# A change to a kernel

A Trainium2 kernel in raw Bass. Each change is traced through the code before it is run; then its result is given, and at the end why.

## The inputs

From the reference program:

~~~python
kernel_name = 'mk_gnn_preln_d2_gnn_r32_c0e4cc'
~~~

The reference program's inputs, by name, type and shape:

~~~text
x: float32 [3125, 256]
src: int32 [53125]
dst: int32 [53125]
edge_type_16: int32 [53125]
L0_gnn_U: float32 [4, 256, 16]
L0_gnn_Dmat: float32 [256, 256]
L0_gnn_head_w: float32 [4]
L1_gnn_relvectors: float32 [16, 256]
L1_gnn_w_ih: float32 [768, 256]
L1_gnn_w_hh: float32 [768, 256]
L1_gnn_b_ih: float32 [768]
L1_gnn_b_hh: float32 [768]
~~~

## The kernel

This version passes the check below. Parts that the changes do not touch are left out, as marked.

~~~python
import concourse.bass as bass
from concourse import mybir
from contextlib import ExitStack
FRONT = 192
PAD_NODE = 1 << 20
WINDOW = 125
TILES = 18
BIG = 1.0e30
HALO_EDGES = 128
def gnn_kernel(nc, x, edges, U, Dmat, head_w, rel, w_ih, w_hh, b_ih, b_hh, out):
    fp32, int32, bf16 = mybir.dt.float32, mybir.dt.int32, mybir.dt.bfloat16
    ALU, ACT = mybir.AluOpType, mybir.ActivationFunctionType
    AXX = mybir.AxisListType.X
    N, D = x.shape
    K, _, R = U.shape
    KR = K * R
    RELS = rel.shape[0]
    G3 = w_ih.shape[0]
    W, C = WINDOW, TILES
    NW = N // W
    SPAN = C * 128
    EP = edges.shape[1]
    E = EP - FRONT - SPAN - 256
    EF = E // W
    CH = D // 128
# ... lines 26 to 28 left out
    PAIRS = NW // 2
    EPS, THRESH = 1e-5, 0.5 * 0.1
    assert N == NW * W and NW % 2 == 1 and BLOCKS <= NW and E == EF * W and C == CHUNKS[-1][1]
    ctx = ExitStack()
    with ctx:
        def sb(name, shape, dt=fp32):
            return ctx.enter_context(nc.sbuf_tensor(name, shape, dt))
        def sem(name):
            return ctx.enter_context(nc.semaphore(name))
        zu_table = nc.dram_tensor("zu_table", [N, KR], fp32, kind="Internal").ap()
        h2_table = nc.dram_tensor("h2_table", [N, D], fp32, kind="Internal").ap()
        logit_table = nc.dram_tensor("logit_table", [K, BLOCKS * SPAN], fp32, kind="Internal").ap()
# ... lines 41 to 48 stand in the diff
        kind_col = sb("kind_col", [128, NW, C])
        ident = sb("ident", [128, 128])
        iota_w = sb("iota_w", [128, 128])
        iota_p = sb("iota_p", [128, 1])
        win_first = sb("win_first", [128, NW])
# ... lines 54 to 65 stand in the diff
            v = SH[0:p, at:at + n]
            return v if dt == fp32 else v.bitcast(dt)
        rows_i = part(3 * C, 0, NW * 128, int32)
        rows_f = part(3 * C, NW * 128, NW * 128)
        at = 2 * NW * 128
        dcur = part(W, at, EF, int32)
# ... lines 72 to 83 left out
        setup = sb("setup", [128, 3536])
        def carve(region, p, sizes):
            at, views = 0, []
            for q, size in zip(p, sizes):
                n = size if isinstance(size, int) else size[0] * size[1]
                v = region[0:q, at:at + n]
# ... lines 90 to 97 stand in the diff
        rest = sb("rest", [W, 2, KR])
# ... lines 99 to 105 stand in the diff
        tdiff = sb("tdiff", [1, NW])
        bad = sb("bad", [1, 3])
        general = sb("general", [1, 1], int32)
        hw = sb("hw", [KR, K])
# ... lines 110 to 116 stand in the diff
        relT = sb("relT", [128, CH * RELS])
        brow = sb("brow", [1, 2, G3])
        bfull = sb("bfull", [1, 4 * D])
        halo_i = sb("halo_i", [K * C, 2, HALO], int32)
        cutf = sb("cutf", [K * C, 2, HALO])
        oh = sb("oh", [128, 2, C * W])
# ... lines 123 to 129 stand in the diff
        ohk = sb("ohk", [128, C * RELS])
# ... lines 131 to 138 left out
        aggT = sb("aggT", [KR, W])
# ... lines 140 to 142 left out
        tmp = sb("tmp", [W, D])
        h2s = sb("h2s", [W, 2, D])
        banks = [ctx.enter_context(nc.psum_tensor(f"bank{i}", [128, 512], fp32)) for i in range(8)]
        def ps(i, p, a, b):
            return banks[i][0:p, a:b]
        l_dst = sem("l_dst")
        l_x = [sem(f"l_x{i}") for i in range(5)]
        l_small = sem("l_small")
        l_rows = sem("l_rows")
        l_gru = sem("l_gru")
        l_bc = [sem(f"l_bc{h}") for h in range(2)]
        l_halo = [sem(f"l_halo{h}") for h in range(2)]
        l_h2 = [sem(f"l_h2{h}") for h in range(2)]
# ... lines 156 to 168 left out
        c_ident = sem("c_ident")
        v_half = sem("v_half")
        a_cnt = sem("a_cnt")
        c_const = sem("c_const")
        c_first = sem("c_first")
        v_chk = sem("v_chk")
# ... lines 175 to 178 left out
        p_tot = sem("p_tot")
        starts_ready = sem("starts_ready")
# ... lines 181 to 186 stand in the diff
        a_head = sem("a_head")
        v_bst = sem("v_bst")
        v_mv = sem("v_mv")
        a_rstd = sem("a_rstd")
        v_nmr = sem("v_nmr")
        a_hn = sem("a_hn")
        p_hT = sem("p_hT")
# ... lines 194 to 200 stand in the diff
        oht_made = sem("oht_made")
# ... lines 202 to 224 left out
        grad_made = sem("grad_made")
        x1_made = sem("x1_made")
# ... lines 227 to 267 left out
        any_red_kept = sem("any_red_kept")
# ... lines 269 to 275 stand in the diff
        block = ctx.enter_context(nc.Block())
        def flat(t3, t, n):
            f = t3.rearrange("p a b -> p (a b)") if len(t3.shape) == 3 else t3
            return f[:, bass.ds(t * n, n)]
        def windows(eng, body):
            with eng.Fori(0, PAIRS) as i:
# ... lines 282 to 287 stand in the diff
                step(2 * i + 1, i, 1, False, False)
                step(2 * i + 2, i + 1, 0, False, False)
            step(NW - 2, PAIRS - 1, 1, False, False)
            step(NW - 1, PAIRS, 0, False, True)
        def way(eng, windowed, by_blocks):
            eng.wait_ge(flag_ready, 1)
# ... lines 294 to 297 left out
            with eng.Else():
                by_blocks()
        @block.sync
        def _(sp):
            for off, to, loaded in ((0, dcur, l_dst), (1, dnext, l_next), (HALO_EDGES + 1, dfar, l_next)):
                sp.dma_start(to, edges[1, FRONT + off:FRONT + off + E].rearrange("(p f) -> p f", p=W)).then_inc(loaded, 16)
# ... lines 304 to 315 stand in the diff
                sp.dma_start(dst_bc[h], bass.AP(edges.tensor, one.offset, [[0, W], [1, SPAN]])).then_inc(l_bc[h], 16)
                hal = edges[1, bass.ds(first + FRONT - 129, (C - 1) * 128 + HALO)]
                sp.dma_start(halo_i[:, h, :], bass.AP(edges.tensor, hal.offset,
                                                      [[128, C], [0, K], [1, HALO]])).then_inc(l_halo[h], 16)
            for i in range(5):
# ... lines 321 to 331 stand in the diff
                sp.wait_ge(st_h2, 16 * (t + 1))
                sp.sem_inc(h2s_free, 1)
# ... lines 334 to 371 left out
            def by_blocks():
# ... lines 373 to 380 left out
                with sp.Fori(0, BLOCKS) as q:
# ... lines 382 to 384 left out
                    for k in range(K):
                        if k:
                            sp.wait_ge(any_row_used, q * K + k + FREE)
                        one = logit_table[k, bass.ds(q * SPAN, SPAN)]
                        sp.dma_start(any_row, bass.AP(logit_table.tensor, one.offset, [[0, W], [1, SPAN]])).then_inc(l_any_row, 16)
                sp.wait_ge(any_most_made, BLOCKS * K * NW + FREE)
                sp.dma_start(most_table.rearrange("(t p) k -> p t k", p=W), any_most[:, :, :]).then_inc(any_most_out, 16)
                with sp.Fori(0, PAIRS) as i:
                    store_h2(2 * i, 0)
# ... lines 394 to 399 stand in the diff
        def _(pool):
            nc.gpsimd.iota(win_first[:, :], pattern=[[W, NW]], base=0, channel_multiplier=0,
                           allow_small_or_imprecise_dtypes=True).then_inc(c_first, 1)
            nc.gpsimd.memset(ident[:, :], 0.0).then_inc(c_pool, 1)
            nc.gpsimd.iota(iota_w[:, :], pattern=[[1, 128]], base=0, channel_multiplier=0,
                           allow_small_or_imprecise_dtypes=True).then_inc(c_const, 1)
            nc.gpsimd.iota(iota_p[:, :], pattern=[[0, 1]], base=0, channel_multiplier=1,
                           allow_small_or_imprecise_dtypes=True).then_inc(c_const, 1)
            nc.gpsimd.iota(node_id[:, :], pattern=[[W, NW]], base=0, channel_multiplier=1,
# ... lines 409 to 415 stand in the diff
            nc.gpsimd.affine_select(out=head_rows[:, :], in_=head_rows[:, :], compare_op=ALU.is_ge, fill=0.0,
                                    base=R * KR, pattern=[[1, KR]], channel_multiplier=-R).then_inc(c_pool, 1)
            pool.wait_ge(c_pool, 3)
            nc.gpsimd.affine_select(out=head_rows[:, :], in_=head_rows[:, :], compare_op=ALU.is_ge, fill=0.0,
                                    base=-R * KR + R - 1, pattern=[[-1, KR]], channel_multiplier=R).then_inc(c_const, 1)
            nc.gpsimd.memset(relw[:, :], 0.0).then_inc(c_const, 1)
            nc.gpsimd.memset(L[:, :, :], -BIG).then_inc(c_const, 1)
            pool.wait_ge(c_pool, 1)
            nc.gpsimd.affine_select(out=ident[:, :], in_=ident[:, :], compare_op=ALU.not_equal, fill=1.0,
                                    base=0, pattern=[[-1, 128]], channel_multiplier=1).then_inc(c_ident, 1)
            def gather(t, i, h, table, to, width, done, layer):
# ... lines 427 to 433 left out
                pool.nop(nofuse=True)
                for c, (a, b) in enumerate(CHUNKS):
                    for j in range(a, b):
                        nc.gpsimd.indirect_dma_start(
                            out=to(h, j), out_offset=None, in_=table,
# ... lines 439 to 445 stand in the diff
                windows(pool, lambda t, i, h: gather(
                    t, i, h, h2_table, lambda h, j: hg[h][:, j, :], D, g_h, 1))
            def block_gather(q, n, index, table, to):
                nc.gpsimd.tensor_copy(sidx[:, n % 2, :], index[:, bass.ds(q * C, C)]).then_inc(any_idx, 1)
                def rows():
# ... lines 451 to 456 left out
            def by_blocks():
# ... lines 458 to 480 left out
                with pool.Fori(0, BLOCKS) as q:
                    pool.wait_ge(any_red_made, q * NW + FREE)
                    pool.nop(nofuse=True)
                    a = block_gather(q, 0, sources, h2_table, lambda j: hg[0][:, j, :])
# ... lines 485 to 495 stand in the diff
            for t in range(SPLIT):
                if t:
                    dve.wait_ge(v_cnt, t)
                nc.vector.tensor_scalar(junk[:, 0:EF], dcur, float(W * t), 0.0, ALU.is_lt, ALU.add,
                                        accum_out=cnt[:, t:t + 1]).then_inc(v_cnt, 1)
# ... lines 501 to 531 stand in the diff
            nc.vector.reduce_max(bad[:, 1:2], tdiff[:, :], axis=AXX).then_inc(v_chk, 1)
            dve.wait_ge(v_chk, 6)
# ... lines 534 to 549 stand in the diff
            nc.vector.reciprocal(hst[:, 4:5], hst[:, 3:4]).then_inc(v_head, 1)
            dve.wait_ge(v_head, 4)
            nc.vector.tensor_tensor(hst[:, 5:6], hst[:, 4:5], hst[:, 2:3], ALU.mult).then_inc(v_head, 1)
# ... lines 553 to 578 stand in the diff
                o = oh[:, h, :].rearrange("p (j w) -> p j w", j=C)
                nc.vector.scalar_tensor_tensor(o, in0, win_first[:, bass.ds(t, 1)], col, ALU.add,
                                               ALU.is_equal).then_inc((oh_made, oh2_made)[layer], 1)
            def target_one_hots(t, i, h):
                dve.wait_ge(l_bc[h], 16 * (i + 1))
                nc.vector.tensor_scalar(ohT, dst_bc[h], node_id[0:W, bass.ds(t, 1)], None, ALU.is_equal).then_inc(oht_made, 1)
# ... lines 585 to 652 left out
            def weigh(t, sums):
                nc.vector.tensor_scalar(den[KR:KR + K, 0, :], sums, 1e-16, None, ALU.add).then_inc(den_made, 1)
# ... lines 655 to 657 left out
                dve.wait_ge(agg_kept, t + 1)
# ... lines 659 to 668 stand in the diff
                dve.wait_ge(stat_made, t + 1)
                dve.nop(nofuse=True)
                nc.vector.bn_aggr(mvw[:, :], stat[:, :]).then_inc(var_made, 1)
            def shift(t):
                dve.wait_ge(ln_made, 2 * t + 2)
                nc.vector.scalar_tensor_tensor(rsw[:, 2:3], mvw[:, 0:1], -1.0, rsw[:, 1:2], ALU.mult, ALU.mult).then_inc(rsw_made, 1)
# ... lines 675 to 713 left out
            def by_blocks():
# ... lines 715 to 786 left out
                def finish(t, i, h):
                    weigh(t, any_agg[KR:KR + K, bass.ds(t * W, W)])
                    renew(t)
                    shift(t)
# ... lines 791 to 794 left out
                with dve.Fori(0, BLOCKS) as q:
                    dve.nop(nofuse=True)
                    with dve.Fori(0, NW) as t:
# ... lines 798 to 803 left out
                        dve.nop(nofuse=True)
                        for c in range(CH):
                            a = any_red[:, bass.ds(t * W + c * N, W)]
# ... lines 807 to 825 stand in the diff
                nc.scalar.activation(junk2, dcur, ACT.Sign, bias=half_below[:, t:t + 1], scale=-1.0,
# ... lines 827 to 838 stand in the diff
            act.wait_ge(a_rstd, 2)
            act.wait_ge(v_nmr, 1)
            def normalise(t, h):
                act.wait_ge(p_hT, t + 1)
# ... lines 843 to 868 stand in the diff
                to = (wihT, whhT)[n]
                nc.scalar.activation(to[:, c, half * G3 // 2:(half + 1) * G3 // 2], ps(6 + g % 2, 128, 0, G3 // 2),
                                     ACT.Copy).then_inc(a_wT, 1)
            act.wait_ge(p_relT, 1)
            nc.scalar.activation(relT[:, :], ps(5, 128, 0, CH * RELS), ACT.Copy).then_inc(a_relT, 1)
            act.wait_ge(p_relw, 1)
            nc.scalar.activation(relw[0:RELS, 0:2 * D], ps(6, RELS, 0, 2 * D), ACT.Copy).then_inc(a_relw, 1)
            nc.scalar.activation(relw[0:RELS, 2 * D:3 * D], ps(7, RELS, 0, D), ACT.Copy).then_inc(a_relw, 1)
            act.sem_inc(h2s_free, CREDIT)
            def cuts(t, h):
                act.wait_ge(cut_raw, t + 1)
                nc.scalar.activation(cutf[:, h, 1:HALO], cut[:, h, 1:HALO], ACT.Copy, scale=-BIG).then_inc(cut_made, 1)
# ... lines 881 to 886 stand in the diff
# ... lines 887 to 889 left out
# ... lines 890 to 895 stand in the diff
                nc.scalar.activation(aggraw[:, :], sums, ACT.Copy).then_inc(agg_kept, 1)
            def normalise_rows(t, h):
                act.wait_ge(var_made, t + 1)
                nc.scalar.activation(rsw[:, 0:1], mvw[:, 1:2], ACT.Ln, bias=eps_col[0:W, :]).then_inc(ln_made, 1)
                act.wait_ge(ln_made, 2 * t + 1)
                nc.scalar.activation(rsw[:, 1:2], rsw[:, 0:1], ACT.Exp, scale=-0.5).then_inc(ln_made, 1)
# ... lines 902 to 904 left out
                nc.scalar.activation(h2s[:, h, :], flat(xs[:, :, :], t, D), ACT.Relu, bias=rsw[:, 2:3],
                                     scale=rsw[:, 1:2]).then_inc(h2_made, 1)
            def gru(t, i, h):
                update(t, h, [ps(c, 128, 0, W) for c in range(CH)])
            def update(t, h, sums):
# ... lines 910 to 914 left out
                for c in range(CH):
                    nc.scalar.activation(redT[:, c * W:(c + 1) * W], sums[c], ACT.Copy).then_inc(red_kept, 1)
# ... lines 917 to 920 left out
# ... lines 921 to 926 stand in the diff
                windows(act, gru)
            def by_blocks():
                with act.Fori(0, BLOCKS) as q:
                    act.wait_ge(any_dif, 2 * q + 2)
                    nc.scalar.activation(V[:, :, KR:KR + K].rearrange("p j k -> p k j"),
# ... lines 932 to 968 stand in the diff
                    last = tr(ps(h, 128, c * W, (c + 1) * W), hn[:, h, c * 128:(c + 1) * 128], ident[0:W, 0:W])
                last.then_inc(p_hT, 1)
            def project(t, h, ahead=True):
# ... lines 972 to 980 stand in the diff
            with pe.Fori(0, PAIRS) as i:
# ... lines 982 to 993 stand in the diff
# ... lines 994 to 996 left out
                for m in range(WC // 2):
                    last = tr(ps(6 + g % 2, 128, m * 128, (m + 1) * 128),
                              wrow[:, n * WC + half * WC // 2 + m, c * 128:(c + 1) * 128], ident[:, :])
# ... lines 1000 to 1011 left out
            def target_rows(t):
                pe.wait_ge(oht_made, t + 1)
                pe.wait_ge(zu3_made, 5 * t + 5)
                for c, (a, b) in enumerate(CHUNKS):
                    for j in range(a, b):
                        for m in range(3):
                            last = mm(ps(c, 128, (j - a) * KR, (j - a + 1) * KR), ohT[:, j * 128:(j + 1) * 128],
                                      zu3[:, m, :], start=m == 0, stop=m == 2)
                    last.then_inc(zd_made[c], 1)
            def relation_counts(h, a, b):
                for j in range(a, b):
                    last = mm(ps(7, RELS, 0, W), ohk[:, j * RELS:(j + 1) * RELS], oh[:, h, j * W:(j + 1) * W],
# ... lines 1024 to 1029 stand in the diff
                last.then_inc(LT_made, 1)
# ... lines 1031 to 1035 left out
                tr(ps(4, 128, 0, K * C), segmax[:, :], ident[0:K * C, 0:K * C]).then_inc(mT_made, 1)
# ... lines 1037 to 1053 stand in the diff
                pe.wait_ge(oh2_made, t + 1)
                for q, (a, b) in enumerate(CHUNKS):
# ... lines 1056 to 1093 left out
            def by_blocks():
                for counted in (any_agg_made, any_red_made):
                    pe.sem_inc(counted, FREE)
                with pe.Fori(0, BLOCKS) as q:
                    pe.wait_ge(any_V, q + 1)
                    pe.wait_ge(any_ohk, q + 1)
                    pe.nop(nofuse=True)
                    with pe.Fori(0, NW) as t:
                        n = q * NW + t
                        pe.wait_ge(any_oh, n + 1)
                        pe.wait_ge(any_agg_kept, 2 * n + FREE)
# ... lines 1105 to 1111 stand in the diff
                    with pe.Fori(0, NW) as t:
# ... lines 1113 to 1133 left out
    rows = []
    for name, before, after in (("src", 0, 0), ("dst", -1, PAD_NODE), ("edge_type_16", 0, 0)):
# ... lines 1136 to 1146 left out
~~~

## The check

Each version is built for the chip and then run in the instruction-level simulator with its race detector on. The run must end, and the outputs must be finite and agree with the reference within bounds. A version can fail by a data race, a semaphore race, a deadlock, NaN or inf, wrong values, a read of memory that it has not written, or a refusal by the build. The simulator fills memory that was never written with NaN and refuses most reads of bytes that still belong to an earlier tile.

## Change 1, to the kernel above

~~~diff
--- before.py
+++ after.py
@@ -41,8 +41,7 @@
         most_table = nc.dram_tensor("most_table", [N, K], fp32, kind="Internal").ap()
         xs = sb("xs", [W, NW, D])
         zus = sb("zus", [W, NW, KR])
-        base_all = sb("base", [128, NW * D])
-        base = base_all[0:W, :].rearrange("p (t d) -> p t d", t=NW)
+        wide = sb("wide", [128, NW * D])
         cnt_rows = sb("cnt_rows", [RELS + 1, N])
         src_col = sb("src_col", [128, NW, C], int32)
         dst_col = sb("dst_col", [128, NW, C])
@@ -54,12 +53,12 @@
         node_id = sb("node_id", [128, NW])
         ones = sb("ones", [128, 1])
         eps_col = sb("eps_col", [128, 1])
-        minus_thresh = sb("minus_thresh", [128, 1])
         starts = sb("starts", [1, NW + 2], int32)
         wihT = sb("wihT", [128, CH, G3])
         whhT = sb("whhT", [128, CH, G3])
         relw = sb("relw", [RELS + 1, 4 * D])
         UV = sb("UV", [KR, D])
+        VV = sb("VV", [128, CH, D])
         shared = sb("shared", [128, 2 * C * D])
         SH = shared[:, :]
         def part(p, at, n, dt=fp32):
@@ -90,8 +89,8 @@
                 views.append(v if isinstance(size, int) else v.rearrange("p (a b) -> p a b", a=size[0]))
                 at += n
             return views
-        Ds, DD, UVV, hn, hTs, junk, junk2 = carve(setup, (128, 128, 128, W, 128, W, W),
-                                                  ((CH, D), (CH, D), (CH, KR + D), (2, D), (2, CH * W), EF, EF))
+        Ds, DD, Us, hn, hTs, junk, junk2 = carve(setup, (128, 128, 128, W, 128, W, W),
+                                                  ((CH, D), (CH, D), (CH, KR), (2, D), (2, CH * W), EF, EF))
         wrow, = carve(setup, (128,), ((2 * G3 // 128, D),))
         layer = sb("layer", [128, 3152])
         zu3 = sb("zu3", [W, 3, KR], bf16)
@@ -99,7 +98,8 @@
         prod, V, cut = carve(layer, (128, 128, K * C), (C * KR, (C, KR + K), (2, HALO)))
         cntT, h2T, redT, rz, nn, dd, outs = carve(layer, (RELS + 1, 128, 128, W, W, W, W),
                                                   ((2, W), CH * W, CH * W, (2, 2 * D), D, D, (2, D)))
-        cnt = sb("cnt", [W, NW + 1])
+        cnt = sb("cnt", [W, NW])
+        misfits = sb("misfits", [W, 1])
         unfit = sb("unfit", [W, 2, EF])
         half_below = sb("half_below", [W, NW])
         tot = sb("tot", [1, NW + 2])
@@ -110,7 +110,7 @@
         hwcol = sb("hwcol", [KR, 1])
         hst = sb("hst", [KR, 8])
         mv = sb("mv", [W, NW, 2])
-        bst = sb("bst", [W, 2, 6])
+        bst = sb("bst", [W, NW, 6])
         rstd = sb("rstd", [W, NW])
         nmr = sb("nmr", [W, NW])
         rels = sb("rels", [RELS, D])
@@ -123,7 +123,9 @@
         any_L = oh[:, 1, 0:BLOCKS * K * C]
         any_near_i = oh[:, 1, BLOCKS * K * C:BLOCKS * (K + 1) * C].bitcast(int32)
         any_agg = setup[0:KR + K, 0:N]
-        any_red = base_all[:, 0:CH * N]
+        any_red = wide[:, 0:CH * N]
+        hrow = wide[0:W, 0:D]
+        hTw = wide[:, D:D + CH * W]
         any_most = sb("any_most", [W, NW, K])
         any_top = sb("any_top", [W, 1])
         most_e = sb("most_e", [128, C * K])
@@ -181,6 +183,7 @@
         v_rowf = sem("v_rowf")
         p_col = sem("p_col")
         a_col = sem("a_col")
+        a_rowf = sem("a_rowf")
         p_gd = sem("p_gd")
         v_gd = sem("v_gd")
         v_head = sem("v_head")
@@ -194,7 +197,14 @@
         v_hT = sem("v_hT")
         p_zub = sem("p_zub")
         v_zu = sem("v_zu")
-        a_base = sem("a_base")
+        zu_free = sem("zu_free")
+        p_flag = sem("p_flag")
+        l_rows2 = sem("l_rows2")
+        a_misfit = sem("a_misfit")
+        l_dense = sem("l_dense")
+        hrow_made = sem("hrow_made")
+        hrow_turned = sem("hrow_turned")
+        hTw_kept = sem("hTw_kept")
         p_wT = sem("p_wT")
         a_wT = sem("a_wT")
         v_bias = sem("v_bias")
@@ -269,7 +279,7 @@
         COUNTS = (4, 12, C)
         CREDIT = 2
         FREE = 1
-        SPLIT = 11
+        SPLIT = 6
         GRP = 512 // (3 * C)
         GROUPS = [(a, min(a + GRP, NW)) for a in range(0, NW, GRP)]
         WC = G3 // 128
@@ -282,6 +292,12 @@
                 body(2 * i, i, 0)
                 body(2 * i + 1, i, 1)
             body(NW - 1, PAIRS, 0)
+        def load_rows(eng, a, b, loaded):
+            with eng.Fori(a, b) as t:
+                first = eng.value_load(starts[0:1, bass.ds(t, 1)], min_val=0, max_val=E)
+                rows = edges[0, bass.ds(first + FRONT, SPAN)]
+                eng.dma_start(rows_i[:, bass.ds(t * 128, 128)],
+                              bass.AP(edges.tensor, rows.offset, [[EP, 3], [128, C], [1, 128]])).then_inc(loaded, 16)
         def overlapped(eng, step):
             step(0, 0, 0, True, False)
             with eng.Fori(0, PAIRS - 1) as i:
@@ -304,12 +320,12 @@
             for i in range(5):
                 a, b = i * NW // 5, (i + 1) * NW // 5
                 sp.dma_start(xs[:, a:b, :], x[a * W:b * W, :].rearrange("(t p) d -> p t d", p=W)).then_inc(l_x[i], 16)
+            sp.dma_start(Ds[:, :, :], Dmat.rearrange("(c p) d -> p c d", p=128)).then_inc(l_dense, 16)
+            hrow_w = head_w.rearrange("(a k) -> a k", a=1)
+            sp.dma_start(hw[:, :], bass.AP(hrow_w.tensor, 0, [[0, KR], [1, K]])).then_inc(l_dense, 16)
+            sp.dma_start(hwcol[:, :], bass.AP(hrow_w.tensor, 0, [[1, K], [0, R], [1, 1]])).then_inc(l_dense, 16)
             sp.wait_ge(starts_ready, 1)
-            with sp.Fori(0, NW) as t:
-                first = sp.value_load(starts[0:1, bass.ds(t, 1)], min_val=0, max_val=E)
-                rows = edges[0, bass.ds(first + FRONT, SPAN)]
-                sp.dma_start(rows_i[:, bass.ds(t * 128, 128)],
-                             bass.AP(edges.tensor, rows.offset, [[EP, 3], [128, C], [1, 128]])).then_inc(l_rows, 16)
+            load_rows(sp, *GROUPS[0], l_rows)
             def load_window(t, h):
                 first = sp.value_load(starts[0:1, bass.ds(t, 1)], min_val=0, max_val=E)
                 one = edges[1, bass.ds(first + FRONT, SPAN)]
@@ -321,11 +337,12 @@
                 a, b = i * NW // 5, (i + 1) * NW // 5
                 sp.wait_ge(v_zu, b)
                 sp.dma_start(zu_table[a * W:b * W, :].rearrange("(t p) d -> p t d", p=W), zus[:, a:b, :]).then_inc(st_zu, 16)
-            sp.wait_ge(a_base, NW + CREDIT)
-            for n, w in enumerate((w_ih, w_hh)):
-                sp.dma_start(wrow[:, n * WC:(n + 1) * WC, :], w.rearrange("(c p) d -> p c d", p=128)).then_inc(l_gru, 16)
-                sp.dma_start(brow[:, n, :], (b_ih, b_hh)[n].rearrange("(a d) -> a d", a=1)).then_inc(l_gru, 16)
-            sp.dma_start(rels[:, :], rel).then_inc(l_gru, 16)
+            def load_gru():
+                sp.wait_ge(v_head, 6)
+                for n, w in enumerate((w_ih, w_hh)):
+                    sp.dma_start(wrow[:, n * WC:(n + 1) * WC, :], w.rearrange("(c p) d -> p c d", p=128)).then_inc(l_gru, 16)
+                    sp.dma_start(brow[:, n, :], (b_ih, b_hh)[n].rearrange("(a d) -> a d", a=1)).then_inc(l_gru, 16)
+                sp.dma_start(rels[:, :], rel).then_inc(l_gru, 16)
             def store_h2(t, h):
                 sp.wait_ge(h2_made, t + 1)
                 sp.dma_start(h2_table[bass.ds(t * W, W), :], h2s[:, h, :]).then_inc(st_h2, 16)
@@ -394,6 +411,8 @@
                     store_h2(2 * i + 1, 1)
                 store_h2(NW - 1, 0)
                 second_layer()
+            load_rows(sp, *GROUPS[2], l_rows)
+            load_gru()
             sp.wait_ge(a_col, 9)
             way(sp, windowed, by_blocks)
         @block.gpsimd
@@ -409,7 +428,6 @@
                            allow_small_or_imprecise_dtypes=True).then_inc(c_const, 1)
             nc.gpsimd.memset(ones[:, :], 1.0).then_inc(c_const, 1)
             nc.gpsimd.memset(eps_col[:, :], EPS).then_inc(c_const, 1)
-            nc.gpsimd.memset(minus_thresh[:, :], -THRESH).then_inc(c_const, 1)
             nc.gpsimd.memset(cnt_rows[:, :], 1.0).then_inc(c_const, 1)
             nc.gpsimd.memset(head_rows[:, :], 1.0).then_inc(c_pool, 1)
             pool.wait_ge(c_pool, 2)
@@ -439,7 +457,7 @@
                             in_offset=bass.IndirectOffsetOnAxis(ap=sidx[:, h, j:j + 1], axis=0),
                         ).then_inc(done[h][c], 16)
             def windowed():
-                pool.wait_ge(a_col, len(GROUPS))
+                pool.wait_ge(a_col, 1)
                 windows(pool, lambda t, i, h: gather(
                     t, i, h, zu_table, lambda h, j: zs[h][:, j * KR:(j + 1) * KR], KR, g_zs, 0))
                 pool.wait_ge(st_h2, 16 * NW)
@@ -485,11 +503,14 @@
                     pool.wait_ge(any_idx, 4 * BLOCKS + q + 1)
                     pool.nop(nofuse=True)
                     a()
+            pool.wait_ge(starts_ready, 1)
+            load_rows(pool, *GROUPS[1], l_rows2)
             pool.wait_ge(st_zu, 16 * 5)
             way(pool, windowed, by_blocks)
         @block.vector
         def _(dve):
             dve.sem_inc(V_made, CREDIT)
+            dve.sem_inc(zu_free, CREDIT)
             dve.wait_ge(c_first, 1)
             nc.vector.tensor_scalar(half_below[:, :], win_first[0:W, :], -0.5, None, ALU.add).then_inc(v_half, 1)
             dve.wait_ge(l_dst, 16)
@@ -501,31 +522,41 @@
             dve.wait_ge(l_next, 32)
             nc.vector.tensor_tensor(unfit[:, 0, :], dcur, dnext, ALU.is_gt).then_inc(v_unfit, 1)
             nc.vector.tensor_tensor(unfit[:, 1, :], dcur, dfar, ALU.is_equal).then_inc(v_unfit, 1)
-            dve.wait_ge(p_gd, 1)
-            nc.vector.tensor_copy(DD[:, :, :].rearrange("p c d -> p (c d)"), ps(4, 128, 0, CH * D)).then_inc(v_gd, 1)
-            dve.wait_ge(l_small, 16 * (3 + CH))
-            for c in range(CH):
-                dve.wait_ge(p_gd, 2 + c)
-                nc.vector.tensor_tensor(UVV[:, c, KR:KR + D], Ds[:, c, :], ps(5 + c, 128, 0, D), ALU.subtract).then_inc(v_gd, 1)
-            dve.wait_ge(v_gd, 3)
-            nc.vector.tensor_scalar(UVV[:, :, KR:KR + D], UVV[:, :, KR:KR + D], 0.25, None, ALU.mult).then_inc(v_gd, 1)
-            dve.wait_ge(v_gd, 4)
-            dve.wait_ge(c_ident, 1)
-            for c in range(CH):
-                d = UVV[:, c, KR + c * 128:KR + (c + 1) * 128]
-                nc.vector.scalar_tensor_tensor(d, ident[:, :], 0.5, d, ALU.mult, ALU.add).then_inc(v_gd, 1)
-            dve.wait_ge(l_small, 16 * (3 + CH))
-            nc.vector.reduce_max(hst[:, 0:1], hw[:, :], axis=AXX).then_inc(v_head, 1)
-            dve.wait_ge(v_head, 1)
-            nc.vector.tensor_scalar(hst[:, 1:2], hst[:, 0:1], -1.0, None, ALU.mult).then_inc(v_head, 1)
+            for i in range(5):
+                a, b = i * NW // 5, (i + 1) * NW // 5
+                dve.wait_ge(l_x[i], 16)
+                for t in range(a, b):
+                    nc.vector.bn_stats(bst[:, t, :], xs[:, t, :]).then_inc(v_bst, 1)
+                for t in range(a, b):
+                    dve.wait_ge(v_bst, t + 1)
+                    nc.vector.bn_aggr(mv[:, t, :], bst[:, t, :]).then_inc(v_mv, 1)
             dve.wait_ge(p_tot, 1)
             nc.vector.tensor_copy(tot[:, 0:NW], ps(7, 1, 0, NW)).then_inc(v_chk, 1)
-            nc.vector.tensor_copy(bad[:, 0:1], ps(7, 1, NW, NW + 1)).then_inc(v_chk, 1)
             dve.wait_ge(v_chk, 1)
             nc.vector.tensor_scalar(tot[:, SPLIT:NW], tot[:, SPLIT:NW], float(E), 0.5, ALU.add, ALU.mult).then_inc(v_chk, 1)
-            dve.wait_ge(v_chk, 3)
+            dve.wait_ge(v_chk, 2)
             nc.vector.tensor_copy(starts[:, 0:NW], tot[:, 0:NW]).then_inc(starts_ready, 1)
+            dve.wait_ge(a_rstd, 2)
+            nc.vector.scalar_tensor_tensor(nmr[:, :], mv[:, :, 0], -1.0, rstd[:, :], ALU.mult, ALU.mult).then_inc(v_nmr, 1)
+            def turn_h(t, h):
+                dve.wait_ge(p_hT, t + 1 + CREDIT)
+                nc.vector.tensor_copy(hTs[:, h, :], ps(h, 128, 0, CH * W)).then_inc(v_hT, 1)
+            def project(t, h, ahead=True):
+                if ahead:
+                    turn_h(t + 1, 1 - h)
+                dve.wait_ge(p_zub, t + 1)
+                dve.nop(nofuse=True)
+                nc.vector.tensor_copy(flat(zus[:, :, :], t, KR), ps(2 + h, W, 0, KR)).then_inc(v_zu, 1)
+                dve.wait_ge(v_zu, t + 1)
+                dve.sem_inc(zu_free, 1)
+            turn_h(0, 0)
+            with dve.Fori(0, PAIRS) as i:
+                project(2 * i, 0)
+                project(2 * i + 1, 1)
+            project(NW - 1, 0, False)
             nc.vector.memset(tot[:, NW:NW + 1], float(E)).then_inc(v_chk, 1)
+            dve.wait_ge(p_flag, 1)
+            nc.vector.tensor_copy(bad[:, 0:1], ps(4, 1, 0, 1)).then_inc(v_chk, 1)
             dve.wait_ge(v_chk, 4)
             nc.vector.tensor_tensor(tdiff[:, :], tot[:, 1:NW + 1], tot[:, 0:NW], ALU.subtract).then_inc(v_chk, 1)
             dve.wait_ge(v_chk, 5)
@@ -534,16 +565,26 @@
             nc.vector.scalar_tensor_tensor(bad[:, 2:3], bad[:, 1:2], float(SPAN), bad[:, 0:1], ALU.is_gt, ALU.add).then_inc(v_chk, 1)
             dve.wait_ge(v_chk, 7)
             nc.vector.tensor_scalar(general[:, :], bad[:, 2:3], 0.5, None, ALU.is_gt).then_inc(flag_ready, 1)
-            for i in range(5):
-                dve.wait_ge(l_x[i], 16)
-                for t in range(i * NW // 5, (i + 1) * NW // 5):
-                    if t >= 2:
-                        dve.wait_ge(v_mv, t - 1)
-                    nc.vector.bn_stats(bst[:, t % 2, :], xs[:, t, :]).then_inc(v_bst, 1)
-                    dve.wait_ge(v_bst, t + 1)
-                    nc.vector.bn_aggr(mv[:, t, :], bst[:, t % 2, :]).then_inc(v_mv, 1)
-            dve.wait_ge(a_rstd, 2)
-            nc.vector.scalar_tensor_tensor(nmr[:, :], mv[:, :, 0], -1.0, rstd[:, :], ALU.mult, ALU.mult).then_inc(v_nmr, 1)
+            dve.wait_ge(l_dense, 48)
+            nc.vector.reduce_max(hst[:, 0:1], hw[:, :], axis=AXX).then_inc(v_head, 1)
+            dve.wait_ge(v_head, 1)
+            nc.vector.tensor_scalar(hst[:, 1:2], hst[:, 0:1], -1.0, None, ALU.mult).then_inc(v_head, 1)
+            dve.wait_ge(p_gd, 1)
+            nc.vector.tensor_copy(DD[:, :, :].rearrange("p c d -> p (c d)"), ps(4, 128, 0, CH * D)).then_inc(v_gd, 1)
+            for c in range(CH):
+                dve.wait_ge(p_gd, 2 + c)
+                nc.vector.tensor_tensor(VV[:, c, :], Ds[:, c, :], ps(2 + c, 128, 0, D), ALU.subtract).then_inc(v_gd, 1)
+            dve.wait_ge(v_gd, 3)
+            nc.vector.tensor_scalar(VV[:, :, :], VV[:, :, :], 0.25, None, ALU.mult).then_inc(v_gd, 1)
+            dve.wait_ge(v_gd, 4)
+            dve.wait_ge(c_ident, 1)
+            for c in range(CH):
+                d = VV[:, c, c * 128:(c + 1) * 128]
+                nc.vector.scalar_tensor_tensor(d, ident[:, :], 0.5, d, ALU.mult, ALU.add).then_inc(v_gd, 1)
+            for g in (1, 2):
+                a, b = GROUPS[g]
+                dve.wait_ge((l_rows, l_rows2, l_rows)[g], 16 * (GROUPS[0][1] + b - a if g == 2 else b - a))
+                nc.vector.tensor_copy(rows_f[:, a * 128:b * 128], rows_i[:, a * 128:b * 128]).then_inc(v_rowf, 1)
             dve.wait_ge(a_head, 2)
             nc.vector.reduce_sum(hst[:, 3:4], hw[:, :], axis=AXX).then_inc(v_head, 1)
             dve.wait_ge(v_head, 3)
@@ -553,26 +594,6 @@
             dve.wait_ge(v_head, 5)
             dve.wait_ge(p_gd, 4)
             nc.vector.tensor_scalar(UV[:, :], ps(4, KR, 0, D), hst[:, 5:6], None, ALU.mult).then_inc(v_head, 1)
-            def turn_h(t, h):
-                dve.wait_ge(p_hT, t + 1 + CREDIT)
-                nc.vector.tensor_copy(hTs[:, h, :], ps(h, 128, 0, CH * W)).then_inc(v_hT, 1)
-            def project(t, h, ahead=True):
-                if ahead:
-                    turn_h(t + 1, 1 - h)
-                dve.wait_ge(p_zub, t + 1)
-                dve.nop(nofuse=True)
-                nc.vector.tensor_copy(flat(zus[:, :, :], t, KR), ps(2 + h, W, 0, KR)).then_inc(v_zu, 1)
-            turn_h(0, 0)
-            with dve.Fori(0, PAIRS) as i:
-                project(2 * i, 0)
-                project(2 * i + 1, 1)
-            project(NW - 1, 0, False)
-            dve.wait_ge(l_rows, 16 * NW)
-            nc.vector.tensor_copy(rows_f, rows_i).then_inc(v_rowf, 1)
-            dve.wait_ge(l_gru, 16 * 5)
-            nc.vector.tensor_tensor(bfull[:, 0:2 * D], brow[:, 0, 0:2 * D], brow[:, 1, 0:2 * D], ALU.add).then_inc(v_bias, 1)
-            nc.vector.tensor_copy(bfull[:, 2 * D:3 * D], brow[:, 0, 2 * D:3 * D]).then_inc(v_bias, 1)
-            nc.vector.tensor_copy(bfull[:, 3 * D:4 * D], brow[:, 1, 2 * D:3 * D]).then_inc(v_bias, 1)
             def one_hots(t, h, layer):
                 in0 = iota_w[:, 0:W].unsqueeze(1).broadcast_to([128, C, W])
                 col = flat(dst_col[:, :, :], t, C).unsqueeze(2).broadcast_to([128, C, W])
@@ -659,10 +680,10 @@
                 nc.vector.tensor_tensor(aggT[:, :], aggraw[:, :], ps(4, KR, 0, W), ALU.mult).then_inc(aggT_made, 1)
             def renew(t):
                 dve.wait_ge(grad_made, t + 1)
-                nc.vector.tensor_tensor(tmp[:, :], ps(5, W, 0, D), base_all[0:W, bass.ds(t * D, D)], ALU.add).then_inc(x1_made, 1)
+                nc.vector.tensor_scalar(tmp[:, :], ps(6, W, 0, D), THRESH, 0.0, ALU.subtract, ALU.max).then_inc(x1_made, 1)
                 dve.wait_ge(x1_made, 2 * t + 1)
                 xt = flat(xs[:, :, :], t, D)
-                nc.vector.scalar_tensor_tensor(xt, tmp[:, :], 0.0, xt, ALU.max, ALU.add).then_inc(x1_made, 1)
+                nc.vector.tensor_tensor(xt, xt, tmp[:, :], ALU.add).then_inc(x1_made, 1)
                 dve.wait_ge(x1_made, 2 * t + 2)
                 dve.nop(nofuse=True)
                 nc.vector.bn_stats(stat[:, :], xt).then_inc(stat_made, 1)
@@ -807,19 +828,19 @@
                             nc.vector.tensor_tensor(a, a, ps(c, 128, 0, W), ALU.add).then_inc(any_red_kept, 1)
                 windows(dve, lambda t, i, h: mix_gates(t, h))
             dve.sem_inc(outs_free, CREDIT)
-            dve.wait_ge(c_const, 10)
+            dve.wait_ge(l_gru, 16 * 5)
+            nc.vector.tensor_tensor(bfull[:, 0:2 * D], brow[:, 0, 0:2 * D], brow[:, 1, 0:2 * D], ALU.add).then_inc(v_bias, 1)
+            nc.vector.tensor_copy(bfull[:, 2 * D:3 * D], brow[:, 0, 2 * D:3 * D]).then_inc(v_bias, 1)
+            nc.vector.tensor_copy(bfull[:, 3 * D:4 * D], brow[:, 1, 2 * D:3 * D]).then_inc(v_bias, 1)
+            dve.wait_ge(c_const, 9)
             dve.wait_ge(a_col, 9)
             way(dve, windowed, by_blocks)
         @block.scalar
         def _(act):
             nc.scalar.preload_act_table_set("natural_log_exp_and_others")
-            act.dma_start(Ds[:, :, :], Dmat.rearrange("(c p) d -> p c d", p=128)).then_inc(l_small, 16)
             for c in range(CH):
-                act.dma_start(UVV[:, c, 0:KR].rearrange("p (k r) -> p k r", k=K),
+                act.dma_start(Us[:, c, :].rearrange("p (k r) -> p k r", k=K),
                               U[:, c * 128:(c + 1) * 128, :].rearrange("k d r -> d k r")).then_inc(l_small, 16)
-            hrow = head_w.rearrange("(a k) -> a k", a=1)
-            act.dma_start(hw[:, :], bass.AP(hrow.tensor, 0, [[0, KR], [1, K]])).then_inc(l_small, 16)
-            act.dma_start(hwcol[:, :], bass.AP(hrow.tensor, 0, [[1, K], [0, R], [1, 1]])).then_inc(l_small, 16)
             act.wait_ge(l_dst, 16)
             act.wait_ge(v_half, 1)
             for t in range(SPLIT, NW):
@@ -827,12 +848,9 @@
                                      accum_out=cnt[:, t:t + 1]).then_inc(a_cnt, 1)
                 act.wait_ge(a_cnt, t - SPLIT + 1)
             act.wait_ge(v_unfit, 2)
-            nc.scalar.activation(unfit[:, :, :], unfit[:, :, :], ACT.Relu, accum_out=cnt[:, NW:NW + 1]).then_inc(a_cnt, 1)
-            act.wait_ge(v_head, 2)
-            nc.scalar.activation(hw[:, :], hw[:, :], ACT.Exp, bias=hst[:, 1:2]).then_inc(a_head, 1)
-            nc.scalar.activation(hst[:, 2:3], hwcol[:, :], ACT.Exp, bias=hst[:, 1:2]).then_inc(a_head, 1)
+            nc.scalar.activation(unfit[:, :, :], unfit[:, :, :], ACT.Relu, accum_out=misfits[:, :]).then_inc(a_misfit, 1)
             act.wait_ge(v_mv, NW)
-            act.wait_ge(c_const, 10)
+            act.wait_ge(c_const, 9)
             nc.scalar.activation(rstd[:, :], mv[:, :, 1], ACT.Ln, bias=eps_col[0:W, :]).then_inc(a_rstd, 1)
             act.wait_ge(a_rstd, 1)
             nc.scalar.activation(rstd[:, :], rstd[:, :], ACT.Exp, scale=-0.5).then_inc(a_rstd, 1)
@@ -843,26 +861,27 @@
                 act.nop(nofuse=True)
                 nc.scalar.activation(hn[:, h, :], flat(xs[:, :, :], t, D), ACT.Relu, bias=nmr[:, bass.ds(t, 1)],
                                      scale=rstd[:, bass.ds(t, 1)]).then_inc(a_hn, 1)
-            def dense_part(t, h, ahead=True):
-                if ahead:
-                    normalise(t + 2, h)
-                act.wait_ge(v_zu, t + 1)
-                act.nop(nofuse=True)
-                nc.scalar.activation(base_all[0:W, bass.ds(t * D, D)], ps(2 + h, W, KR, KR + D), ACT.Identity,
-                                     bias=minus_thresh[0:W, :]).then_inc(a_base, 1)
             normalise(0, 0)
             normalise(1, 1)
-            with act.Fori(0, PAIRS - 1) as i:
-                dense_part(2 * i, 0)
-                dense_part(2 * i + 1, 1)
-            dense_part(NW - 3, 0)
-            dense_part(NW - 2, 1, False)
-            dense_part(NW - 1, 0, False)
-            for n, to in enumerate((src_col, dst_col, kind_col)):
-                for g, (a, b) in enumerate(GROUPS):
-                    act.wait_ge(p_col, g + 1)
-                    v = ps(5 + g, 128, 0, (b - a) * 3 * C).rearrange("p (t n j) -> p t n j", n=3, j=C)
+            with act.Fori(1, PAIRS) as i:
+                normalise(2 * i, 0)
+                normalise(2 * i + 1, 1)
+            normalise(NW - 1, 0)
+            def keep_columns(g):
+                a, b = GROUPS[g]
+                act.wait_ge(p_col, g + 1)
+                v = ps(5 + g, 128, 0, (b - a) * 3 * C).rearrange("p (t n j) -> p t n j", n=3, j=C)
+                for n, to in enumerate((src_col, dst_col, kind_col)):
                     nc.scalar.activation(to[:, a:b, :], v[:, :, n, :], ACT.Copy).then_inc(a_col, 1)
+            a, b = GROUPS[0]
+            act.wait_ge(l_rows, 16 * b)
+            nc.scalar.activation(rows_f[:, 0:b * 128], rows_i[:, 0:b * 128], ACT.Copy).then_inc(a_rowf, 1)
+            keep_columns(0)
+            act.wait_ge(v_head, 2)
+            nc.scalar.activation(hw[:, :], hw[:, :], ACT.Exp, bias=hst[:, 1:2]).then_inc(a_head, 1)
+            nc.scalar.activation(hst[:, 2:3], hwcol[:, :], ACT.Exp, bias=hst[:, 1:2]).then_inc(a_head, 1)
+            keep_columns(1)
+            keep_columns(2)
             for g in range(8):
                 n, c, half = g // 4, g // 2 % 2, g % 2
                 act.wait_ge(p_wT, g + 1)
@@ -881,6 +900,7 @@
             def attend(t, i, h, first, last):
                 if not first:
                     normalise_rows(t - 1, 1 - h)
+                keep_turned(t)
                 act.wait_ge(dif_made, t + 1)
                 nc.scalar.activation(V[:, :, KR:KR + K], dif[:, :].rearrange("p (j k) -> p j k", k=K), ACT.Exp,
                                      scale=float(R) ** -0.5).then_inc(P_made, 1)
@@ -890,6 +910,17 @@
                 act.wait_ge(cnt_made, t + 1)
                 act.nop(nofuse=True)
                 nc.scalar.activation(cnt_rows[0:RELS, bass.ds(t * W, W)], ps(7, RELS, 0, W), ACT.Copy).then_inc(cnt_kept, 1)
+                if not last:
+                    dense_row(t + 1)
+            def dense_row(t):
+                if not (isinstance(t, int) and t == 0):
+                    act.wait_ge(hrow_turned, t)
+                    act.nop(nofuse=True)
+                nc.scalar.activation(hrow, flat(xs[:, :, :], t, D), ACT.Relu, bias=nmr[:, bass.ds(t, 1)],
+                                     scale=rstd[:, bass.ds(t, 1)]).then_inc(hrow_made, 1)
+            def keep_turned(t):
+                act.wait_ge(hrow_turned, t + 1)
+                nc.scalar.activation(hTw, ps(5, 128, 0, CH * W), ACT.Copy).then_inc(hTw_kept, 1)
             def keep_sums(t, sums):
                 act.wait_ge(den_made, t + 1)
                 act.nop(nofuse=True)
@@ -921,6 +952,7 @@
             def windowed():
                 cuts(0, 0)
                 act.sem_inc(cnt_kept, 1)
+                dense_row(0)
                 overlapped(act, attend)
                 normalise_rows(NW - 1, 0)
                 act.wait_ge(cnt_kept, NW + 1)
@@ -932,37 +964,30 @@
                                          dif[:, :].rearrange("p (k j) -> p k j", k=K), ACT.Exp,
                                          scale=float(R) ** -0.5).then_inc(any_P, 1)
                 def finish(t, i, h):
+                    keep_turned(t)
                     keep_sums(t, any_agg[0:KR, bass.ds(t * W, W)])
                     normalise_rows(t, h)
-                windows(act, finish)
+                dense_row(0)
+                with act.Fori(0, PAIRS) as i:
+                    finish(2 * i, i, 0)
+                    dense_row(2 * i + 1)
+                    finish(2 * i + 1, i, 1)
+                    dense_row(2 * i + 2)
+                finish(NW - 1, PAIRS, 0)
                 act.wait_ge(any_red_kept, CH * BLOCKS * NW + FREE)
                 windows(act, lambda t, i, h: update(t, h, [any_red[:, bass.ds(t * W + c * N, W)] for c in range(CH)]))
             way(act, windowed, by_blocks)
         @block.tensor
         def _(pe):
             pe.sem_inc(p_hT, CREDIT)
-            pe.sem_inc(a_base, CREDIT)
             mm, tr = nc.tensor.matmul, nc.tensor.transpose
-            pe.wait_ge(l_small, 16 * (3 + CH))
-            for a in range(CH):
-                for c in range(CH):
-                    last = mm(ps(4, 128, a * D, (a + 1) * D), Ds[:, c, a * 128:(a + 1) * 128], Ds[:, c, :],
-                              start=c == 0, stop=c == CH - 1)
-            last.then_inc(p_gd, 1)
-            pe.wait_ge(v_gd, 1)
-            for a in range(CH):
-                for c in range(CH):
-                    last = mm(ps(5 + a, 128, 0, D), DD[:, c, a * 128:(a + 1) * 128], Ds[:, c, :],
-                              start=c == 0, stop=c == CH - 1)
-                last.then_inc(p_gd, 1)
-            pe.wait_ge(v_gd, 6)
-            for c in range(CH):
-                last = mm(ps(4, KR, 0, D), UVV[:, c, 0:KR], UVV[:, c, KR:KR + D], start=c == 0, stop=c == CH - 1)
-            last.then_inc(p_gd, 1)
             pe.wait_ge(v_cnt, SPLIT)
-            pe.wait_ge(a_cnt, NW - SPLIT + 1)
-            pe.wait_ge(c_const, 10)
-            mm(ps(7, 1, 0, NW + 1), ones[0:W, :], cnt[:, :], start=True, stop=True).then_inc(p_tot, 1)
+            pe.wait_ge(a_cnt, NW - SPLIT)
+            pe.wait_ge(c_const, 9)
+            mm(ps(7, 1, 0, NW), ones[0:W, :], cnt[:, :], start=True, stop=True).then_inc(p_tot, 1)
+            pe.wait_ge(a_misfit, 1)
+            mm(ps(4, 1, 0, 1), ones[0:W, :], misfits[:, :], start=True, stop=True).then_inc(p_flag, 1)
+            pe.wait_ge(l_small, 16 * CH)
             def turn_h(t, h):
                 pe.wait_ge(a_hn, t + 1)
                 for c in range(CH):
@@ -972,9 +997,9 @@
                 if ahead:
                     turn_h(t + 1, 1 - h)
                 pe.wait_ge(v_hT, t + 1)
-                pe.wait_ge(a_base, t + 1)
+                pe.wait_ge(zu_free, t + 1)
                 for c in range(CH):
-                    last = mm(ps(2 + h, W, 0, KR + D), hTs[:, h, c * W:(c + 1) * W], UVV[:, c, :],
+                    last = mm(ps(2 + h, W, 0, KR), hTs[:, h, c * W:(c + 1) * W], Us[:, c, :],
                               start=c == 0, stop=c == CH - 1)
                 last.then_inc(p_zub, 1)
             turn_h(0, 0)
@@ -982,12 +1007,35 @@
                 project(2 * i, 0)
                 project(2 * i + 1, 1)
             project(NW - 1, 0, False)
-            pe.wait_ge(v_rowf, 1)
-            for g, (a, b) in enumerate(GROUPS):
+            def turn_rows_of_edges(g):
+                a, b = GROUPS[g]
                 for t in range(a, b):
                     last = tr(ps(5 + g, 128, (t - a) * 3 * C, (t - a + 1) * 3 * C), rows_f[:, t * 128:(t + 1) * 128],
                               ident[0:3 * C, 0:3 * C])
                 last.then_inc(p_col, 1)
+            pe.wait_ge(a_rowf, 1)
+            turn_rows_of_edges(0)
+            pe.wait_ge(l_dense, 48)
+            pe.wait_ge(v_chk, 4)
+            pe.wait_ge(v_zu, NW)
+            for a in range(CH):
+                for c in range(CH):
+                    last = mm(ps(4, 128, a * D, (a + 1) * D), Ds[:, c, a * 128:(a + 1) * 128], Ds[:, c, :],
+                              start=c == 0, stop=c == CH - 1)
+            last.then_inc(p_gd, 1)
+            pe.wait_ge(v_gd, 1)
+            for a in range(CH):
+                for c in range(CH):
+                    last = mm(ps(2 + a, 128, 0, D), DD[:, c, a * 128:(a + 1) * 128], Ds[:, c, :],
+                              start=c == 0, stop=c == CH - 1)
+                last.then_inc(p_gd, 1)
+            pe.wait_ge(v_gd, 6)
+            for c in range(CH):
+                last = mm(ps(4, KR, 0, D), Us[:, c, :], VV[:, c, :], start=c == 0, stop=c == CH - 1)
+            last.then_inc(p_gd, 1)
+            for g in (1, 2):
+                pe.wait_ge(v_rowf, g)
+                turn_rows_of_edges(g)
             pe.wait_ge(l_gru, 16 * 5)
             pe.wait_ge(a_col, 9)
             for g in range(8):
@@ -1024,6 +1072,7 @@
                               start=j == 0, stop=j == C - 1)
                 return last
             def attend(t, h, ahead):
+                turn_row(t)
                 pe.wait_ge(L_made, 3 * t + 3)
                 for s in range(3):
                     last = tr(ps(3, K * C, s * 128, (s + 1) * 128), L[:, s:s + C, :].rearrange("p j k -> p (j k)"), ident[:, :])
@@ -1037,17 +1086,27 @@
                 relation_counts(h, *COUNTS[0:2])
                 if ahead:
                     target_rows(t + 1)
+                dense_part(t)
                 pe.wait_ge(V_made, t + 1 + CREDIT)
                 for j in range(C):
                     last = mm(ps(5, KR + K, 0, W), V[:, j, :], oh[:, h, j * W:(j + 1) * W], start=j == 0, stop=j == C - 1)
                 last.then_inc(agg_made, 1)
                 relation_counts(h, *COUNTS[1:3]).then_inc(cnt_made, 1)
                 step_rows(t)
+            def turn_row(t):
+                pe.wait_ge(hrow_made, t + 1)
+                for c in range(CH):
+                    last = tr(ps(5, 128, c * W, (c + 1) * W), hrow[:, c * 128:(c + 1) * 128], ident[0:W, 0:W])
+                last.then_inc(hrow_turned, 1)
+            def dense_part(t):
+                pe.wait_ge(hTw_kept, t + 1)
+                for c in range(CH):
+                    mm(ps(6, W, 0, D), hTw[:, c * W:(c + 1) * W], VV[:, c, :], start=c == 0, stop=False)
             def step_rows(t):
                 pe.wait_ge(rec_made, t + 1)
                 mm(ps(4, KR, 0, W), head_rows[KR:KR + K, :], den[KR:KR + K, 1, :], start=True, stop=True).then_inc(wide_made, 1)
                 pe.wait_ge(aggT_made, t + 1)
-                mm(ps(5, W, 0, D), aggT[:, :], UV[:, :], start=True, stop=True).then_inc(grad_made, 1)
+                mm(ps(6, W, 0, D), aggT[:, :], UV[:, :], start=False, stop=True).then_inc(grad_made, 1)
             pe.sem_inc(red_made, CREDIT)
             def gru(t, i, h):
                 turn_rows(t, i, h)
@@ -1105,7 +1164,11 @@
                         for j in range(C):
                             mm(ps(5, KR + K, 0, W), V[:, j, :], oh[:, 0, j * W:(j + 1) * W], start=j == 0, stop=j == C - 1)
                         relation_counts(0, 0, C).then_inc(any_agg_made, 1)
-                windows(pe, lambda t, i, h: step_rows(t))
+                def finish(t, i, h):
+                    turn_row(t)
+                    dense_part(t)
+                    step_rows(t)
+                windows(pe, finish)
                 with pe.Fori(0, BLOCKS) as q:
                     pe.wait_ge(any_g, 16 * C * (4 * BLOCKS + q + 1))
                     pe.nop(nofuse=True)
~~~

### Trace

1. The diff, in order.
- `base` becomes `wide`, holding `hrow` (columns 0 to D) and `hTw` (the next CH*W). `any_red` still aliases it.
- `minus_thresh` goes; `VV` arrives; `UVV` in `setup` shrinks to `Us`.
- `cnt` loses a column to `misfits`; `bst` gets NW slots.
- New semaphores: `a_rowf`, `zu_free`, `p_flag`, `l_rows2`, `a_misfit`, `l_dense`, `hrow_made`, `hrow_turned`, `hTw_kept`. `a_base` goes. SPLIT is 6.
- Edge rows load in three groups: group 0 and group 2 on SP (`l_rows`), group 1 on Pool (`l_rows2`). The Ds, hw and hwcol loads move to SP.
- `load_gru` waits `v_head` 6. Pool's column wait becomes `a_col` 1.
- DVE: statistics and projection come before the flag, then the head and VV.
- ACT: `dense_part` goes; `keep_columns`, `dense_row` and `keep_turned` arrive.
- PE: bank 4 takes the flag, banks 2 to 4 the Gram products, bank 5 the turned row, bank 6 the dense product plus gradient.

2. Constants. Pool's `c_const` increments are iota_w, iota_p, node_id, ones, eps_col, cnt_rows, head_rows, relw and L: nine without `minus_thresh`, if the unprinted end of the node_id line increments as before. The waits became 9. `v_chk`: tot copy 1, scale 2, memset 3, bad copy 4, tdiff 5, max 6, bad 7. Waits 2, 4, 5, 6 and 7 match. `v_head` reaches 6 at UV. `v_gd` runs 1, 3, 4, 6. `a_cnt` gives NW-6. `l_small` totals 32 with CH 2, `l_dense` totals 48.

3. Projection. `zu_free` starts at 2 and PE waits `t + 1`. At t=0 and 1 the credit passes; at t=2 copy 0 must be done, so bank 2 is free. At t=NW-1, copy NW-3 must be done. `hTs[1-h]` is rewritten after `p_hT` of t+1, which PE issues after the matmul of t-1; MATMULs complete in program order. Bank 1-h is free because the matmul of t-1 waited `v_hT`. ACT's `Fori(1, PAIRS)` covers windows 2 to NW-2, then NW-1. The counts close.

4. Is there a cycle in setup? DVE reaches `v_head` 2 before waiting `p_gd` 1. PE needs `a_rowf`, `l_dense`, `v_chk` 4 and `v_zu` NW, all from earlier work. ACT passes `p_col` 1, then `v_head` 2, then waits `p_col` 2. PE delivers that after `p_gd` 4 and `v_rowf` 1, and DVE makes `v_rowf` without needing ACT's later columns. No cycle. Banks 2 and 3 are released by `v_zu` NW, bank 4 by `v_chk` 4.

5. Does `wrow` overwrite live `setup` data? `v_head` 6 follows `p_gd` 4, which follows every PE read of hn, hTs, Ds, DD and Us. DVE's read of Ds precedes `v_gd` 3. This closes.

6. Windowed dense part. `dense_row(0)` writes `hrow`; `turn_row(0)` writes bank 5; `keep_turned(0)` copies it; `dense_part(0)` waits `hTw_kept` 1, so the later V product into bank 5 is safe. For t=1, `hrow` is rewritten after `hrow_turned` 1. Bank 5 is rewritten after `step_rows(0)` waited `aggT_made` 1, which follows `agg_kept`; that follows `den_made`. For bank 6, `keep_turned(1)` stands after `normalise_rows(0)`, whose `var_made` follows `renew(0)`, so DVE has read bank 6. The last trip makes no further row, by `if not last`.

7. Accumulation. `dense_part` opens bank 6 with `start=c == 0` and UV adds with `start=False`. No printed attention matmul uses bank 6 in between (banks 0 to 2, 3, 4, 5 and 7 are seen). The PSUM page of the Trainium skill makes the add hold while the written bits stay set. `max(sum - THRESH, 0) + x` equals the old expression. The DVE instruction has one PSUM input.

8. Block path. After the last aggregation into bank 5, `turn_row(0)` waits only `hrow_made` 1. ACT can give that after `any_dif`, well before DVE has consumed the last aggregate. The printed waits do not protect bank 5 there, if the unprinted consumer reads it directly. This needs `general` to be set; whether the drawn graph does that is not shown.

9. Pool now starts at `a_col` 1. Window 0 needs group 0's src_col, which is that first increment. Later groups rely on the zs release, whose lines are left out. Consumers pass `a_col` 9 first. Whether `zs` shares bytes with `rows_i` is also left out.

10. Edge-row semaphores. Suspicion: can different increments meet a partial wait? GRP is 512 // 54 = 9, so group 0 is windows 0 to 8. SP issues nine DMAs, each `.then_inc(loaded, 16)` on `l_rows`, and ACT waits `act.wait_ge(l_rows, 16 * b)`, which is 144. Later SP issues `load_rows(sp, *GROUPS[2], l_rows)` on the same semaphore.

11. What precedes group 2 on SP? The printed waits are `starts_ready` and `sp.wait_ge(v_zu, b)` up to NW. The chain for `v_zu` is a_hn, p_hT, v_hT, p_zub, v_zu. None of it waits for `l_rows`, and ACT's wait comes after its last `normalise`. So `v_zu` NW can be reached while ACT still stands at 144.

12. Suppose eight group-0 DMAs have finished and the ninth is at 15 of 16: the value is 143. One early increment of window 18 makes 144 and ACT copies `rows_i[:, 0:1152]` with bytes missing. Does the shared SP queue prevent this? The Trainium skill's DMA page says completion is not FIFO per issuing engine, and that two in-flight DMAs sharing a semaphore can satisfy a wait early. Queue order does not close it.

13. DVE's waits differ: group 1 has `l_rows2` alone with its full total, and group 2 waits the complete `l_rows` total. Only ACT's wait is partial. The x loads, by contrast, have five semaphores. In likely timing group 0 lands long before, so values would often still be right; the missing ordering remains.

14. Weighing: setup, projection and the windowed dense path close. The block-path bank 5 access is conditional on an untaken or taken branch that is not shown. The partial `l_rows` wait lies on the common path, and group 2's increments are unordered with it. The forecast is a semaphore race, with doubt over whether the detector treats one SP queue as ordered.

Verdict before the run: it fails with a semaphore race (chance of passing: 42 in 100).

### Result

The version failed with a data race.

~~~text
RaceCondition: Single-core race (core 0)
READ(ident) without proper synchronization with prior op WRITE(ident) which is Pool instruction #19, but this READ is only synchronized with Pool instructions through #18.
Prior Instruction I-598 :  PL TensorScalarAffineSelect out=[dt.float32@ident_set:[[128, 128], [1, 128]]] in=[R[Pool_val_1065353216_599], dt.float32@ident_set:[[128, 128], [1, 128]]] base=0 pattern=[[-1, 128]] channel_multiplier=1 compare_op=AluOpType.not_equal fill_value=nan  update:S[c_ident]++1
Current Instruction I-3400 :  PE Matmult wait:S[a_hn]>=1 out=[dt.float32@bank0_set:[[512, 128], [1, 125]]] in=[dt.float32@ident_set:[[128, 125], [1, 125]], dt.float32@setup_set+1152:[[3536, 125], [1, 128]]] start_tensor_calc=True stop_tensor_calc=True is_transpose=True tile_size=(128, 128) tile_position=(0, 0) 
~~~

## Trying a fix

The message says that the PE transpose waiting a_hn 1 reads ident, synchronized with Pool only through #18; Pool #19, the affine_select raising c_ident, writes it. PE waits `c_const` 9, whose increments all precede that write, and ACT's `a_hn` adds no later Pool event. Formerly `pe.wait_ge(v_gd, 6)` stood before `turn_h(0, 0)` and carried DVE's `c_ident` wait; moving the Gram products below the projection set the fault off. PE must wait `c_ident` 1 before its first transpose, which covers all its later ones. Steps 10 to 13 hold another missing order: group 2's `l_rows` increments are ordered neither after ACT's wait for 144 nor after the increments it counts. SP must wait for group 0's total before issuing group 2.

~~~diff
--- before.py
+++ after.py
@@ -412,4 +412,5 @@
                 store_h2(NW - 1, 0)
                 second_layer()
+            sp.wait_ge(l_rows, 16 * GROUPS[0][1])
             load_rows(sp, *GROUPS[2], l_rows)
             load_gru()
@@ -988,4 +989,5 @@
             pe.wait_ge(a_misfit, 1)
             mm(ps(4, 1, 0, 1), ones[0:W, :], misfits[:, :], start=True, stop=True).then_inc(p_flag, 1)
+            pe.wait_ge(c_ident, 1)
             pe.wait_ge(l_small, 16 * CH)
             def turn_h(t, h):
~~~

PE's new wait depends only on Pool's setup, which needs nothing from PE, so every transpose follows the finished ident without a cycle. SP's new wait asks for 144, supplied by nine DMAs it has already issued, so group 2's increments follow those that ACT counts. No space or count changes. The remaining risk is a fault hidden behind the first: the early Pool gathers at `a_col` 1 rest on an unprinted placement of `zs`, and step 8's block path stays unproved. Chance of passing: 66 in 100.

The patched version passed the check.

The pass confirms that the patched version meets no reported race; it was not run on a chip. Both edits cure by real waits, but neither was run alone, so the `l_rows` edit is not proven needed. It gives up overlap between group 0's loads and group 2's. "PE must wait" and "SP must wait" are too strong: ACT could wait `c_ident` before `normalise(0, 0)`, and group 2 could have its own semaphore.

## Why change 1 failed

The rule comes from the Trainium skill's architecture overview: engines synchronize only through semaphores, and unsynced access to the same memory is a real hazard. Before the change, DVE's `dve.wait_ge(c_ident, 1)` reached PE through `v_gd`. For the second fault, an increment that a `wait_ge` did not count is safe when ordered after the wait or after the increments counted; group 2's increments of `l_rows` are ordered after neither. A chip could read zeros on the diagonal (not run).

The trace in hindsight. Step 3 checked banks and `hTs` slots, then wrote "The counts close", without tracing who writes the third operand of `tr(..., ident[0:W, 0:W])`. Step 4 tested the moved block for a cycle and for its banks, never listing the orderings that left with `pe.wait_ge(v_gd, 6)`. Step 2 counted `c_const` to nine but missed that `ident` signals on `c_ident`, after the ninth. Step 14 then said that the projection closes, which is false, and forecast a semaphore race where the run gave a data race.

Steps 10 to 13 named a second missing order, in ACT's partial wait on `l_rows`. It follows from the printed waits, but the first run stopped at another pair, and the patched version closed both at once, so no run shows it alone. Step 8's conditional doubt about bank 5 stands in lines that the patch leaves alone; the pass does not settle it, since whether the drawn graph sets `general` is not shown.

To carry over. When a block of work is moved later on an engine, list every wait that went with it, including indirect ones through another engine, and check each operand still read earlier (here the constant `ident`) against the semaphore of its last write.
